# A change to a kernel

A Trainium2 kernel in Tile for eight cores. Each change is traced through the code before it is run; then its result is given, and at the end why.

## The inputs

From the reference program:

~~~python
kernel_name = 'mk_conv_preact_d2_conv_nchw512_ab1c07'
_drawn_inputs = setup_float32
def setup_float32(seed: int = 0):
    np.random.seed(seed)
    _w = jnp.asarray
    def _rec_inputs():
        import jax
        import jax.numpy as jnp
        _gk = jax.random.key(0)
        x = -0.0002928 + 1 * jax.random.normal(jax.random.fold_in(_gk, 1), (8, 512, 32, 32), jnp.float32)
        return x
    x = _rec_inputs()
    def _L0_conv_setup():
        import jax, jax.numpy as jnp
        import numpy as np
        DIM = 512
        NUM_HEADS = 8
        KEY_DIM = 64
        VALUE_DIM = 64
        key = jax.random.key(0)
        k1, k2, k3, k4, k5 = jax.random.split(key, 5)
        s = DIM ** (-0.5)
        x = jax.random.normal(k1, (8, DIM, 32, 32), dtype=jnp.float32)
        query_proj = jax.random.normal(k2, (NUM_HEADS, KEY_DIM, DIM), dtype=jnp.float32) * s
        key_proj = jax.random.normal(k3, (DIM, KEY_DIM), dtype=jnp.float32) * s
        value_proj = jax.random.normal(k4, (DIM, VALUE_DIM), dtype=jnp.float32) * s
        out_proj = jax.random.normal(k5, (DIM, NUM_HEADS, VALUE_DIM), dtype=jnp.float32) * s
        return {'x': x, 'query_proj': query_proj, 'key_proj': key_proj, 'value_proj': value_proj, 'out_proj': out_proj}
    _L0_conv_all = _L0_conv_setup()
    _L0_conv_in = {k: v for k, v in _L0_conv_all.items() if k in ('query_proj', 'key_proj', 'value_proj', 'out_proj', )}
    del _L0_conv_all
    def _L1_conv_setup():
        import jax, jax.numpy as jnp
        import numpy as np
        key = jax.random.key(0)
        k1, k2, k3, k4, k5 = jax.random.split(key, 5)
        B, Cin, H, W = (64, 512, 28, 28)
        Cout, Rout, Rin, KH, KW = (512, 128, 128, 3, 3)
        scale = 0.05
        return {'x': jax.random.normal(k1, (B, Cin, H, W), dtype=jnp.float32), 'first_factor': jax.random.normal(k2, (Rin, Cin), dtype=jnp.float32) * scale, 'core_tensor': jax.random.normal(k3, (Rout, Rin, KH, KW), dtype=jnp.float32) * scale, 'last_factor': jax.random.normal(k4, (Cout, Rout), dtype=jnp.float32) * scale, 'bias': jax.random.normal(k5, (Cout,), dtype=jnp.float32) * scale}
    _L1_conv_all = _L1_conv_setup()
    _L1_conv_in = {k: v for k, v in _L1_conv_all.items() if k in ('first_factor', 'core_tensor', 'last_factor', 'bias', )}
    del _L1_conv_all
    return {
        "x": x,
        "L0_conv_query_proj": _L0_conv_in["query_proj"],
        "L0_conv_key_proj": _L0_conv_in["key_proj"],
        "L0_conv_value_proj": _L0_conv_in["value_proj"],
        "L0_conv_out_proj": _L0_conv_in["out_proj"],
        "L1_conv_first_factor": _L1_conv_in["first_factor"],
        "L1_conv_core_tensor": _L1_conv_in["core_tensor"],
        "L1_conv_last_factor": _L1_conv_in["last_factor"],
        "L1_conv_bias": _L1_conv_in["bias"],
    }
def setup_float32(seed=0):
    import zlib
    import numpy as np
    out = dict(_drawn_inputs(seed))
    spreads = {}
    factors = {}
    for name, (base, spread) in spreads.items():
        noise = np.random.default_rng([zlib.crc32(name.encode()), seed]).standard_normal(out[name].shape)
        drawn = base * np.exp(spread * noise) if base else spread * noise
        out[name] = jnp.asarray(drawn.astype(out[name].dtype))
    for name, factor in factors.items():
        out[name] = (out[name] * factor).astype(out[name].dtype)
    return out
def setup_inputs():
    return {k: jnp.asarray(v).astype(jnp.bfloat16) for k, v in setup_float32(0).items()}
~~~

## The kernel

This version passes the check below.

~~~python
import numpy as np
from contextlib import ExitStack
import ml_dtypes
import concourse.bass as bass
import concourse.tile as tile
from concourse import mybir
from concourse.libnrt import (
    PhysicalAddress,
    get_dma_mask_from_physical,
    logical_to_physical_core_id,
)
F32 = mybir.dt.float32
BF16 = mybir.dt.bfloat16
ACT = mybir.ActivationFunctionType
ALU = mybir.AluOpType
def input_shard_spec():
    return {"x": (("core_a", "core_b", "hbm"), None, None, None)}
def kernel(tc: tile.TileContext, ins: dict, outs: list) -> None:
    nc = tc.nc
    out = outs[0]
    x = ins["x"][0].rearrange("(t p) h w -> p t (h w)", p=128)
    wq = ins["L0_conv_query_proj"].rearrange("h k d -> (h k) d").rearrange("(c p) d -> p c d", p=128)
    wk = ins["L0_conv_key_proj"].rearrange("(t p) k -> p t k", p=128)
    wv = ins["L0_conv_value_proj"].rearrange("(t p) k -> p t k", p=128)
    wo = ins["L0_conv_out_proj"].rearrange("d h v -> d (h v)").rearrange("(t p) e -> p t e", p=128)
    ff = ins["L1_conv_first_factor"]
    core = ins["L1_conv_core_tensor"].rearrange("p q a b -> p q (a b)")
    lf = ins["L1_conv_last_factor"].rearrange("(t p) r -> p t r", p=128)
    bias = ins["L1_conv_bias"].rearrange("(t p) -> p t", p=128)
    ident_np = np.eye(128, dtype=np.float32).astype(ml_dtypes.bfloat16)
    group_np = np.kron(np.eye(8), np.full((16, 16), 1.0 / 16)).astype(np.float32)
    ident_d = nc.inline_tensor(ident_np, name="ident_c")
    group_d = nc.inline_tensor(group_np, name="group_c")
    with (
        tc.tile_pool(name="const", bufs=1) as cp,
        tc.tile_pool(name="pp", bufs=3) as pp,
        tc.tile_pool(name="small", bufs=4) as sp,
        tc.tile_pool(name="psM", bufs=2, space=bass.MemoryType.PSUM) as psM,
        ExitStack() as tail_pools,
    ):
        loop_pools = ExitStack()
        psS = loop_pools.enter_context(tc.tile_pool(name="psS", bufs=2, space=bass.MemoryType.PSUM))
        psO = loop_pools.enter_context(tc.tile_pool(name="psO", bufs=1, space=bass.MemoryType.PSUM))
        fixed = tc.manual_schedule(
            engines={mybir.EngineType.PE, mybir.EngineType.Activation, mybir.EngineType.DVE}
        )
        fixed.__enter__()
        res = cp.tile([128, 8, 4, 4, 256], BF16, name="res")
        collective = tc.collective(replica_groups=[list(range(8))], shared_outs=[res[:]], sems=12)
        cc_ = collective.__enter__()
        x_sb = cp.tile([128, 4, 1024], BF16, name="x_sb")
        for t in (0, 2):
            nc.sync.dma_start(out=x_sb[:, t, :], in_=x[:, t, :])
            nc.scalar.dma_start(out=x_sb[:, t + 1, :], in_=x[:, t + 1, :])
        nc.scalar.preload_act_table_set("natural_log_exp_and_others")
        group = cp.tile([128, 128], F32, name="group")
        nc.sync.dma_start(out=group[:], in_=group_d[:, :])
        ident = cp.tile([128, 128], BF16, name="ident")
        nc.sync.dma_start(out=ident[:], in_=ident_d[:, :])
        wq_n = cp.tile([128, 4, 512], BF16, name="wq_n")
        for cols in (slice(0, 256), slice(256, 512)):
            nc.sync.dma_start(out=wq_n[:, :, cols], in_=wq[:, :, cols])
        wkk = cp.tile([128, 4, 128], BF16, name="wkk")
        nc.sync.dma_start(out=wkk[:, :, 0:64], in_=wk)
        wv_n = cp.tile([128, 4, 64], BF16, name="wv_n")
        nc.sync.dma_start(out=wv_n[:], in_=wv)
        wo_n = cp.tile([128, 4, 512], BF16, name="wo_n")
        nc.sync.dma_start(out=wo_n[:], in_=wo)
        ff_n = cp.tile([128, 512], BF16, name="ff_n")
        nc.sync.dma_start(out=ff_n[:], in_=ff[:, :])
        lf_n = cp.tile([128, 4, 128], BF16, name="lf_n")
        nc.sync.dma_start(out=lf_n[:], in_=lf)
        core_n = cp.tile([128, 128, 9], BF16, name="core_n")
        nc.sync.dma_start(out=core_n[:], in_=core)
        bias_b = cp.tile([128, 4], BF16, name="bias_b")
        with nc.allow_non_contiguous_dma(reason="512 bias words"):
            nc.sync.dma_start(out=bias_b[:], in_=bias)
        warm = cp.tile([128, 512], BF16, name="warm")
        nc.vector.memset(warm[:], 0.0)
        pw = psM.tile([128, 512], F32, name="pw", tag="m")
        def keep_warm(k):
            for _ in range(k):
                nc.tensor.matmul(pw[:], lhsT=warm[:, 0:128], rhs=warm[:], start=True, stop=True)
        eps = cp.tile([128, 1], F32, name="eps")
        nc.vector.memset(eps[:], 1e-5)
        v_sb = cp.tile([128, 8, 65], BF16, name="v_sb")
        nc.gpsimd.memset(v_sb[:, :, 64:65], 1.0)
        half_group = cp.tile([128, 128], F32, name="half_group")
        nc.gpsimd.tensor_scalar(out=half_group[:], in0=group[:], scalar1=0.5, scalar2=None, op0=ALU.mult)
        part_group = cp.tile([128, 128], F32, name="part_group")
        nc.gpsimd.tensor_scalar(out=part_group[:], in0=group[:], scalar1=0.625, scalar2=None, op0=ALU.mult)
        rpad = cp.tile([128, 34, 34], BF16, name="rpad")
        nc.gpsimd.memset(rpad[:], 0.0)
        nc.gpsimd.tensor_copy(out=wkk[:, :, 64:128], in_=wkk[:, :, 0:64])
        bias_sb = cp.tile([128, 4], F32, name="bias_sb")
        nc.gpsimd.tensor_copy(out=bias_sb[:], in_=bias_b[:])
        def stats_dve(st, pieces, name):
            bn = sp.tile([128, len(pieces), 6], F32, name="bn_" + name)
            for j, piece in enumerate(pieces):
                nc.vector.bn_stats(out=bn[:, j, :], in_=piece)
            nc.vector.bn_aggr(out=st, in_=bn[:])
            nc.vector.scalar_tensor_tensor(
                out=st[:, 1:2], in0=st[:, 0:1], scalar=st[:, 0:1], in1=st[:, 1:2], op0=ALU.mult, op1=ALU.add
            )
        def stats_act(st, src, copy, name):
            junk = pp.tile([128, 1024], BF16, name="junk", bufs=2)
            n = src.shape[-1]
            nc.scalar.activation(
                out=junk[:, 0:n], in_=src, func=ACT.Square, scale=1.0 / 32.0, accum_out=st[:, 1:2]
            )
            if copy is None:
                junk = pp.tile([128, 1024], BF16, name="junk", bufs=2)
                nc.scalar.activation(
                    out=junk[:, 0:n], in_=src, func=ACT.Copy, scale=1.0 / 1024.0, accum_out=st[:, 0:1]
                )
            else:
                nc.scalar.activation(out=copy, in_=src, func=ACT.Copy, accum_out=st[:, 0:1])
        def moments(mean, var, ps):
            nc.vector.tensor_scalar(
                out=var, in0=ps[:, 0:1], scalar1=ps[:, 0:1], scalar2=ps[:, 1:2], op0=ALU.mult, op1=ALU.subtract
            )
            nc.vector.tensor_copy(out=mean, in_=ps[:, 0:1])
        def variance(ps, k, name):
            mean = sp.tile([128, k], F32, name="mean_" + name)
            var = sp.tile([128, k], F32, name="var_" + name)
            if k == 1:
                moments(mean[:], var[:], ps[:, 0, :])
            else:
                nc.vector.tensor_copy(out=mean[:], in_=ps[:, :, 0])
                nc.vector.tensor_tensor(out=var[:], in0=mean[:], in1=mean[:], op=ALU.mult)
                nc.vector.tensor_tensor(out=var[:], in0=var[:], in1=ps[:, :, 1], op=ALU.subtract)
            return mean, var
        def inverse_deviation(var, k, name):
            scale = sp.tile([128, k], F32, name="scale_" + name)
            nc.scalar.activation(out=scale[:], in_=var[:], func=ACT.Ln, scale=-1.0, bias=eps[:])
            nc.scalar.activation(out=scale[:], in_=scale[:], func=ACT.Exp, scale=-0.5)
            return scale
        def normalise(out, src, mean, scale):
            nc.vector.tensor_scalar(out=out, in0=src, scalar1=mean, scalar2=scale, op0=ALU.subtract, op1=ALU.mult)
        stats1 = cp.tile([128, 4, 2], F32, name="stats1")
        stats1b = cp.tile([128, 2], F32, name="stats1b")
        stats_act(stats1[:, 1, :], x_sb[:, 1, :], None, "a")
        stats_act(stats1b, x_sb[:, 3, 640:1024], None, "a")
        bn1 = [sp.tile([128, 2, 6], F32, name="bn1") for _ in range(3)]
        def gather_stats(t, bn):
            for j in range(2):
                nc.vector.bn_stats(out=bn[:, j, :], in_=x_sb[:, t, j * 512:min((j + 1) * 512, 640 if t == 3 else 1024)])
        def finish_stats(ts):
            for t in ts:
                nc.vector.bn_aggr(out=stats1[:, t, :], in_=bn1[(0, 2, 3).index(t)][:])
            for t in ts:
                nc.vector.scalar_tensor_tensor(
                    out=stats1[:, t, 1:2], in0=stats1[:, t, 0:1], scalar=stats1[:, t, 0:1], in1=stats1[:, t, 1:2],
                    op0=ALU.mult, op1=ALU.add,
                )
        gather_stats(0, bn1[0])
        finish_stats((0,))
        gather_stats(2, bn1[1])
        gather_stats(3, bn1[2])
        finish_stats((2, 3))
        wqT = cp.tile([128, 4, 512], BF16, name="wqT")
        woT = cp.tile([128, 4, 512], BF16, name="woT")
        factorsT = cp.tile([128, 8, 128], BF16, name="factorsT")
        coreT = cp.tile([128, 9, 128], BF16, name="coreT")
        keep_warm(17)
        pq16 = psS.tile([128, 4, 512], BF16, name="ps")
        def transpose_wq(t):
            for c in range(4):
                nc.tensor.transpose(pq16[:, t, c * 128:(c + 1) * 128], wq_n[:, c, t * 128:(t + 1) * 128], ident[:])
        for t in range(2):
            transpose_wq(t)
        ps1 = psM.tile([128, 4, 2], F32, name="ps1", tag="m")
        nc.tensor.matmul(ps1[:, 0:3, :], lhsT=group[:], rhs=stats1[:, 0:3, :], start=True, stop=True)
        nc.tensor.matmul(ps1[:, 3, :], lhsT=group[:], rhs=stats1b[:], start=True, stop=False)
        nc.tensor.matmul(ps1[:, 3, :], lhsT=part_group[:], rhs=stats1[:, 3, :], start=False, stop=True)
        for t in range(2):
            nc.scalar.copy(out=wqT[:, t, :], in_=pq16[:, t, :])
        mean1, var1 = variance(ps1, 4, "a")
        scale1 = inverse_deviation(var1, 4, "a")
        for t in range(2, 4):
            transpose_wq(t)
        nc.scalar.copy(out=wqT[:, 2:4, :], in_=pq16[:, 2:4, :])
        keep_warm(1)
        xn = cp.tile([128, 4, 1024], BF16, name="xn")
        def normalise_x(cols, ts=range(4)):
            for t in ts:
                normalise(xn[:, t, cols], x_sb[:, t, cols], mean1[:, t:t + 1], scale1[:, t:t + 1])
        normalise_x(slice(0, 256))
        normalise_x(slice(256, 512))
        ones = cp.tile([128, 1], F32, name="ones")
        nc.gpsimd.memset(ones[:], 1.0)
        good = cp.tile([128, 2, 4], F32, name="good")
        nc.gpsimd.memset(good[:], 0.0)
        kk = cp.tile([128, 1024], BF16, name="kk")
        q_sb = cp.tile([128, 4, 1024], BF16, name="q_sb")
        shift = cp.tile([128, 1], F32, name="shift")
        mean_x = sp.tile([128, 4], F32, name="mean_x")
        nc.gpsimd.tensor_copy(out=mean_x[:, 0:3], in_=stats1[:, 0:3, 0])
        nc.gpsimd.tensor_scalar(
            out=mean_x[:, 3:4], in0=stats1[:, 3, 0:1], scalar1=0.625, scalar2=stats1b[:, 0:1], op0=ALU.mult, op1=ALU.add
        )
        nc.gpsimd.tensor_tensor(out=mean_x[:], in0=mean_x[:], in1=mean1[:], op=ALU.subtract)
        mean_xn = sp.tile([128, 4], BF16, name="mean_xn")
        nc.gpsimd.tensor_tensor(out=mean_xn[:], in0=mean_x[:], in1=scale1[:], op=ALU.mult)
        early = psS.tile([128, 256], F32, name="ps")
        def project_key_mean():
            pm = psO.tile([128, 1], F32, name="pm", tag="po")
            for t in range(4):
                nc.tensor.matmul(
                    pm[:], lhsT=wkk[:, t, :], rhs=mean_xn[:, t:t + 1], start=t == 0, stop=t == 3
                )
            nc.scalar.activation(out=shift[:], in_=pm[:], func=ACT.Copy, scale=-1.0)
        def project_k(first, end):
            pk = psM.tile([128, end - first], F32, name="pk", tag="m")
            for t in range(4):
                nc.tensor.matmul(pk[:], lhsT=wkk[:, t, :], rhs=xn[:, t, first:end], start=t == 0, stop=t == 3)
                if t < 3:
                    yield
            nc.vector.tensor_scalar(out=kk[:, first:end], in0=pk[:], scalar1=shift[:], scalar2=None, op0=ALU.add)
        def project_q_pair(g, u):
            pq = psM.tile([128, 2, 256], F32, name="pq", tag="m")
            cols = slice(u * 256, (u + 1) * 256)
            for i in range(2):
                for t in range(4):
                    c = 2 * g + i
                    nc.tensor.matmul(
                        pq[:, i, :], lhsT=wqT[:, t, c * 128:(c + 1) * 128], rhs=xn[:, t, cols],
                        start=t == 0, stop=t == 3,
                    )
                    if t % 2 == 1 and (i, t) != (1, 3):
                        yield
            nc.vector.tensor_copy(out=q_sb[:, 2 * g:2 * g + 2, cols], in_=pq[:])
        def project_q_quarter(u):
            pair = [psM.tile([128, 2, 256], F32, name="pair", tag="m") for _ in range(2)]
            cols = slice(u * 256, (u + 1) * 256)
            for half in range(2):
                for g in range(2):
                    for t in range(4):
                        for r in range(2):
                            i = half ^ r
                            rows = slice(r * 64, (r + 1) * 64)
                            nc.tensor.matmul(
                                pair[i][:, g, :], lhsT=wqT[rows, t, (2 * g + i) * 128:(2 * g + i + 1) * 128],
                                rhs=xn[rows, t, cols], start=half == 0 and g == 0 and t == 0,
                                stop=half == 1 and g == 1 and t == 3, skip_group_check=True,
                            )
                    if half == 1:
                        for i in range(2):
                            nc.vector.tensor_copy(out=q_sb[:, 2 * g + i, cols], in_=pair[i][:, g, :])
                    yield
        def project_first():
            pk = psM.tile([128, 256], F32, name="pk", tag="m")
            pq = [psM.tile([128, 256], F32, name="pq0", tag="m"), early]
            for t in range(4):
                nc.tensor.matmul(pk[:], lhsT=wkk[:, t, :], rhs=xn[:, t, 0:256], start=t == 0, stop=t == 3)
                for c in range(2):
                    nc.tensor.matmul(
                        pq[c][:], lhsT=wqT[:, t, c * 128:(c + 1) * 128], rhs=xn[:, t, 0:256], start=t == 0, stop=t == 3
                    )
            nc.scalar.activation(out=kk[:, 0:128], in_=pk[:, 0:128], func=ACT.Identity, bias=shift[:])
            nc.scalar.copy(out=q_sb[:, 0, 0:256], in_=pq[0][:])
            nc.scalar.activation(out=kk[:, 128:256], in_=pk[:, 128:256], func=ACT.Identity, bias=shift[:])
            nc.vector.tensor_copy(out=q_sb[:, 1, 0:256], in_=pq[1][:])
        def project_v(half):
            pv = psM.tile([128, 4, 64], F32, name="pv", tag="m")
            for i in range(4):
                m = half * 4 + i
                for t in range(4):
                    nc.tensor.matmul(
                        pv[:, i, :], lhsT=xn[:, t, m * 128:(m + 1) * 128], rhs=wv_n[:, t, :],
                        start=t == 0, stop=t == 3,
                    )
                if i == 1:
                    yield
            nc.vector.tensor_copy(out=v_sb[:, half * 4:half * 4 + 4, 0:64], in_=pv[:])
        def run(gen):
            for _ in gen:
                pass
        def turn_weights(turned, parts):
            pt = psM.tile([128, len(parts), 128], BF16, name="ptw", tag="m")
            for t, part in enumerate(parts):
                nc.tensor.transpose(pt[:, t, :], part, ident[:])
                if t == 3 and len(parts) > 4:
                    yield
            nc.vector.tensor_copy(out=turned, in_=pt[:])
        x1 = cp.tile([128, 4, 1024], BF16, name="x1")
        xn2 = cp.tile([128, 4, 1024], BF16, name="xn2")
        stats2 = cp.tile([128, 4, 2], F32, name="stats2")
        steps = [(u, g, m) for u in range(4) for g in range(2) for m in range(8)]
        scores = {}
        now = 0
        def emit_scores(s):
            u, g, m = s
            ps = psS.tile([128, 2, 512], F32, name="ps")
            for cc in range(2):
                for e in range(2):
                    nc.tensor.matmul(
                        ps[:, e, cc * 256:(cc + 1) * 256],
                        lhsT=kk[e * 64:(e + 1) * 64, m * 128:(m + 1) * 128],
                        rhs=q_sb[e * 64:(e + 1) * 64, 2 * g + cc, u * 256:(u + 1) * 256], start=True, stop=True,
                    )
            scores[s] = ps
        def transpose_o(quad):
            u, g = divmod(quad, 2)
            if g == 0:
                turned_o[u] = pp.tile([128, 4, 256], BF16, name="oT", bufs=2)
            pt = psO.tile([128, 2, 1024], BF16, name="pto", tag="po")
            for i in range(4):
                nc.tensor.transpose(
                    pt[:, 0, i * 128:(i + 1) * 128], quad_out[quad][:, i].rearrange("p e v -> p (e v)"), ident[:]
                )
            nc.vector.tensor_copy(
                out=turned_o[u][:, 2 * g:2 * g + 2, :].rearrange("p c n -> p (c n)"), in_=pt[:, 0, 0:512]
            )
            if quad in (1, 2):
                turn_wo((quad + 1,), pt[:, 1:2, 0:512])
        def paired(left, right, k):
            pair = [psM.tile([128, 512], F32, name="pair", tag="m") for _ in range(2)]
            for half in range(2):
                for c in range(k):
                    for r in range(2):
                        i = half ^ r
                        rows = slice(r * 64, (r + 1) * 64)
                        nc.tensor.matmul(
                            pair[i][:], lhsT=left(i, c, rows), rhs=right(i, c, rows),
                            start=half == 0 and c == 0, stop=half == 1 and c == k - 1, skip_group_check=True,
                        )
                    if (half, c) != (1, k - 1):
                        yield
            return pair
        def project_q_rows(c0):
            pair = yield from paired(
                lambda i, t, rows: wqT[rows, t, (c0 + i) * 128:(c0 + i + 1) * 128],
                lambda i, t, rows: xn[rows, t, 512:1024], 4,
            )
            for i in range(2):
                nc.vector.tensor_copy(out=q_sb[:, c0 + i, 512:1024], in_=pair[i][:])
        def project_out(u):
            oT = turned_o[u]
            pair = yield from paired(
                lambda i, c, rows: oT[rows, c, i::2], lambda i, c, rows: woT[rows, c, :], 4
            )
            for i in range(2):
                cols = slice(i * 512, (i + 1) * 512)
                nc.vector.tensor_tensor(out=x1[:, u, cols], in0=pair[i][:], in1=x_sb[:, u, cols], op=ALU.add)
            if u < 2:
                x1_stats(u)
        def x1_stats(u):
            stats_dve(stats2[:, u, :], [x1[:, u, 0:512], x1[:, u, 512:1024]], "b")
        mean01 = cp.tile([128, 2], F32, name="mean01")
        var01 = cp.tile([128, 2], F32, name="var01")
        def moments2(u):
            ps = psM.tile([128, 2], F32, name="ps2", tag="m")
            nc.tensor.matmul(ps[:], lhsT=group[:], rhs=stats2[:, u, :], start=True, stop=True)
            moments(mean01[:, u:u + 1], var01[:, u:u + 1], ps)
            return
            yield
        queue = []
        side = {}
        turned_o = {}
        ended = [-1, -1]
        def add_extra(gen, ready, soft, hard=10000):
            queue.append([False, ready, soft, hard, gen])
        def run_extras(n, budget):
            while queue:
                due = any(item[3] <= n for item in queue)
                if budget <= 0 and not due:
                    return
                items = [item for item in queue if item[0]]
                if not items:
                    items = [item for item in queue if item[1] <= n]
                    if not due and ended[-2] >= n:
                        return
                if not items:
                    return
                item = min(items, key=lambda it: (it[3] > n, it[2]))
                item[0] = True
                budget -= 1
                if next(item[4], "end") == "end":
                    queue.remove(item)
                    ended.append(n)
        project_key_mean()
        project_first()
        normalise_x(slice(512, 1024), (0,))
        emit_scores(steps[0])
        run(project_k(256, 512))
        normalise_x(slice(512, 1024), (1, 2, 3))
        emit_scores(steps[1])
        later_keys = project_k(512, 1024)
        for _ in range(2):
            next(later_keys)
        add_extra(later_keys, 0, 0, 0)
        add_extra(project_q_pair(1, 0), 0, 3, 4)
        add_extra(project_v(0), 0, 5, 5)
        add_extra(project_v(1), 0, 6, 6)
        add_extra(turn_weights(factorsT[:], [ff_n[:, t * 128:(t + 1) * 128] for t in range(4)]
                               + [lf_n[:, t, :] for t in range(4)]), 49, 49)
        add_extra(turn_weights(coreT[:, 0:5, :], [core_n[:, :, i] for i in range(5)]), 49, 50)
        add_extra(turn_weights(coreT[:, 5:9, :], [core_n[:, :, i] for i in range(5, 9)]), 49, 51)
        for u in range(2):
            add_extra(moments2(u), 49, 52 + u)
        def turn_wo(cs, pt):
            for k, c in enumerate(cs):
                for t in range(4):
                    nc.tensor.transpose(
                        pt[:, k, t * 128:(t + 1) * 128], wo_n[:, t, c * 128:(c + 1) * 128], ident[:]
                    )
            nc.vector.tensor_copy(out=woT[:, cs[0]:cs[-1] + 1, :], in_=pt[:, 0:len(cs), :])
        row_extras = {}
        for at, make in ((17, lambda: project_q_rows(0)), (25, lambda: project_q_rows(2)),
                         (33, lambda: project_out(0)), (41, lambda: project_out(1)), (57, lambda: project_out(2))):
            last = at == 57
            for offset, count in (((0, 2), (1, 2)) if last else ((0, 2), (1, 2), (4, 3), (5, 1))):
                row_extras[at + offset] = (at, make, count)
        for at in (9, 10, 13, 14):
            row_extras[at] = (9, lambda: project_q_quarter(1), 1)
        row_gens = {}
        outputs = {}
        def divide(po, o_sb, first, count):
            po4 = po[:, :, 0:260].rearrange("p e (i v) -> p e i v", v=65)
            nc.vector.tensor_tensor(
                out=o_sb[:, first:first + count].rearrange("p i e v -> p e i v"),
                in0=po4[:, :, first:first + count, 0:64],
                in1=rec_of[id(po)][:, :, first:first + count].unsqueeze(3).to_broadcast([128, 2, count, 64]),
                op=ALU.mult,
            )
        rec_of = {}
        quad_out = []
        def reciprocals(po):
            po4 = po[:, :, 0:260].rearrange("p e (i v) -> p e i v", v=65)
            rec = sp.tile([128, 2, 4], F32, name="rec")
            nc.vector.reciprocal(out=rec[:], in_=po4[:, :, :, 64])
            rec_of[id(po)] = rec
        def count_good(po):
            po4 = po[:, :, 0:260].rearrange("p e (i v) -> p e i v", v=65)
            nc.vector.scalar_tensor_tensor(
                out=good[:], in0=po4[:, :, :, 64], scalar=1e30, in1=good[:], op0=ALU.is_le, op1=ALU.add
            )
        def finish_quad(u, g, n):
            po = outputs.pop((u, g))
            reciprocals(po)
            o_sb = pp.tile([128, 4, 2, 64], BF16, name="o_sb", bufs=4)
            divide(po, o_sb, 0, 4)
            count_good(po)
            quad_out.append(o_sb)
        def accumulate(step, half, p, first, last):
            u, g, m = step
            if first:
                outputs[u, g] = psO.tile([128, 2, 512], F32, name="po")
            po = outputs[u, g]
            for i in range(4):
                for r in range(2):
                    e = half ^ r
                    rows = slice(r * 64, (r + 1) * 64)
                    nc.tensor.matmul(
                        po[:, e, i * 65:(i + 1) * 65], lhsT=p[rows, e, i * 128:(i + 1) * 128], rhs=v_sb[rows, m, :],
                        start=first and i == 0, stop=last and i == 3, skip_group_check=True,
                    )
        def accumulate_whole(step, p):
            u, g, m = step
            if m == 0:
                outputs[u, g] = psO.tile([128, 2, 512], F32, name="po")
            po = outputs[u, g]
            for e in range(2):
                for i in range(4):
                    nc.tensor.matmul(
                        po[:, e, i * 65:(i + 1) * 65], lhsT=p[:, e, i * 128:(i + 1) * 128], rhs=v_sb[:, m, :],
                        start=m == 0 and i == 0, stop=m == 7 and i == 3, skip_group_check=True,
                    )
        halved = 7
        plan = {}
        for quad in range(8):
            base = 8 * quad
            own = steps[base:base + 8]
            if quad < halved:
                first = quad % 2
                order = [(base + 7, first, range(0, 4)), (base + 8, first, range(4, 8)),
                         (base + 11, 1 - first, range(0, 4)), (base + 12, 1 - first, range(4, 8))]
                for phase, half, ms in order:
                    plan.setdefault(phase, []).extend((own[m], half) for m in ms)
            else:
                for m in range(8):
                    plan.setdefault(base + max(m, 6), []).append((own[m], None))
        extra_pieces = {0: 2, 1: 2, 2: 1, 3: 2, 4: 2, 6: 1, 49: 2, 50: 2, 53: 2, 54: 1}
        probs = {}
        for n in range(len(steps)):
            now = n
            s = steps[n]
            p = pp.tile([128, 2, 512], BF16, name="p", bufs=14)
            nc.scalar.activation(out=p[:], in_=scores.pop(s)[:], func=ACT.Exp)
            probs[s] = p
            for fn in side.pop(n, ()):
                fn()
            if n + 2 < len(steps):
                emit_scores(steps[n + 2])
            if n == 61:
                for _ in range(4):
                    next(row_gens[57], None)
                oT = pp.tile([128, 4, 256], BF16, name="oT", bufs=2)
            if n == 62:
                pt = psS.tile([128, 2, 1024], BF16, name="ps")
                for i in range(4):
                    nc.tensor.transpose(
                        pt[:, 0, i * 128:(i + 1) * 128], quad_out[-1][:, i].rearrange("p e v -> p (e v)"), ident[:]
                    )
            for step, half in plan.get(n, ()):
                u, g, m = step
                if half is None:
                    accumulate_whole(step, probs.pop(step))
                    finished = m == 7
                else:
                    second = half != (2 * u + g) % 2
                    accumulate(step, half, probs[step], m == 0 and not second, m == 7 and second)
                    if second:
                        probs.pop(step)
                    finished = m == 7 and second
                if finished and n < len(steps) - 1:
                    finish_quad(u, g, n)
            if n % 8 == 6 and 14 <= n < 62:
                transpose_o(n // 8 - 1)
            if n == 5:
                turn_wo((0, 1), psO.tile([128, 2, 512], BF16, name="ptwo", tag="po"))
            run_extras(n, extra_pieces.get(n, 0))
            if n in row_extras:
                at, make, count = row_extras[n]
                if at == n:
                    row_gens[at] = make()
                for _ in range(count):
                    next(row_gens[at], None)
        nc.scalar.copy(out=oT[:, 0:2, :].rearrange("p c n -> p (c n)"), in_=pt[:, 0, 0:512])
        px3 = [psM.tile([128, 512], F32, name="px3", tag="m") for _ in range(2)]
        for par in range(2):
            nc.tensor.matmul(
                px3[par][:], lhsT=ident[:], rhs=x_sb[:, 3, par * 512:(par + 1) * 512], start=True, stop=False
            )
        assert not queue and not probs and not side
        stats2b = sp.tile([128, 2], F32, name="stats2b")
        stats_act(stats2b[:], x1[:, 2, 0:512], None, "u")
        stats_dve(stats2[:, 2, :], [x1[:, 2, 512:1024]], "u")
        scale01 = inverse_deviation(var01, 2, "p")
        po = outputs.pop((3, 1))
        reciprocals(po)
        o_sb = pp.tile([128, 4, 2, 64], BF16, name="o_sb", bufs=4)
        divide(po, o_sb, 0, 2)
        count_good(po)
        divide(po, o_sb, 2, 2)
        loop_pools.close()
        psT = tail_pools.enter_context(tc.tile_pool(name="psT", bufs=4, space=bass.MemoryType.PSUM))
        def bank(dtype=F32):
            return psT.tile([128, 2048 // mybir.dt.size(dtype)], dtype, name="bank")
        def r_part(pr, j, t):
            nc.tensor.matmul(
                pr[j][:], lhsT=factorsT[:, t, :], rhs=xn2[:, t, j * 512:(j + 1) * 512], start=t == 0, stop=t in (1, 3),
                skip_group_check=t >= 2,
            )
        def keep_warm_late(k):
            dummy = bank()
            for _ in range(k):
                nc.tensor.matmul(dummy[:], lhsT=warm[:, 0:128], rhs=warm[:], start=True, stop=True)
        def out_part(par, c):
            nc.tensor.matmul(px3[par][:], lhsT=oT[:, c, par::2], rhs=woT[:, c, :], start=False, stop=c == 3)
        def group_mean(pairs, name):
            ps = bank()
            for i, (weights, st) in enumerate(pairs):
                nc.tensor.matmul(ps[:, 0:2], lhsT=weights[:], rhs=st, start=i == 0, stop=i == len(pairs) - 1)
            return variance(ps[:, 0:2].unsqueeze(1), 1, name)
        for c in range(2):
            out_part(0, c)
        ps_good = bank()
        nc.tensor.matmul(ps_good[0:1, 0:8], lhsT=ones[:], rhs=good[:].rearrange("p e i -> p (e i)"), start=True, stop=True)
        rows_good = sp.tile([1, 1], F32, name="rows_good")
        nc.vector.tensor_reduce(out=rows_good[:], in_=ps_good[0:1, 0:8], axis=mybir.AxisListType.X, op=ALU.add)
        unsafe = cp.tile([1, 1], mybir.dt.int32, name="unsafe")
        nc.vector.tensor_scalar(out=unsafe[:], in0=rows_good[:], scalar1=8192.0, scalar2=None, op0=ALU.is_lt)
        turned = []
        for cc in range(2):
            turned.append(bank(BF16))
            for i in range(2):
                nc.tensor.transpose(
                    turned[cc][:, i * 128:(i + 1) * 128],
                    o_sb[:, cc * 2 + i, :, :].rearrange("p e v -> p (e v)"), ident[:]
                )
        for c in range(2):
            out_part(1, c)
        nc.scalar.copy(out=oT[:, 2, :], in_=turned[0][:, 0:256])
        nc.vector.tensor_copy(out=oT[:, 3, :], in_=turned[1][:, 0:256])
        for u in range(2):
            normalise(xn2[:, u, :], x1[:, u, :], mean01[:, u:u + 1], scale01[:, u:u + 1])
        for par in range(2):
            for c in (2, 3):
                out_part(par, c)
        redo = nc.values_load(unsafe[0:1, 0:1], min_val=0, max_val=1)
        tail_a = sp.tile([128, 2], F32, name="tail_a")
        tail_b = sp.tile([128, 2], F32, name="tail_b")
        stats_act(tail_a, px3[0][:], None, "t")
        bn_t = sp.tile([128, 6], F32, name="bn_t")
        nc.vector.bn_stats(out=bn_t[:], in_=px3[1][:])
        mean_2, var_2 = group_mean([(group, stats2b[:]), (half_group, stats2[:, 2, :])], "u")
        nc.vector.bn_aggr(out=tail_b[:], in_=bn_t[:])
        nc.vector.scalar_tensor_tensor(
            out=tail_b[:, 1:2], in0=tail_b[:, 0:1], scalar=tail_b[:, 0:1], in1=tail_b[:, 1:2],
            op0=ALU.mult, op1=ALU.add,
        )
        scale_2 = inverse_deviation(var_2, 1, "u")
        pr = [psT.tile([128, 512], F32, name="pr", bufs=2) for _ in range(2)]
        for j in range(2):
            r_part(pr, j, 0)
        normalise(xn2[:, 2, :], x1[:, 2, :], mean_2[:, 0:1], scale_2[:, 0:1])
        mean2, var2 = group_mean([(group, tail_a[:]), (half_group, tail_b[:])], "t")
        nc.scalar.copy(out=x1[:, 3, 0:512], in_=px3[0][:])
        for j in range(2):
            r_part(pr, j, 1)
        keep_warm_late(2)
        y_sb = cp.tile([128, 1024], BF16, name="y_sb")
        mine = [cp.tile([128, 4, 256], BF16, name=f"mine{k}") for k in range(4)]
        def residual(k):
            pz = [bank(), bank()]
            for d in range(4):
                nc.tensor.matmul(
                    pz[d // 2][:, (d % 2) * 256:(d % 2 + 1) * 256], lhsT=ident[:],
                    rhs=x1[:, d, k * 256:(k + 1) * 256], start=d % 2 == 0, stop=False, skip_group_check=True,
                )
            return pz
        def convolve(k):
            py = psM.tile([128, 256], F32, name="py", tag="m")
            for a in range(9):
                dy, dx = a // 3, a % 3
                nc.tensor.matmul(
                    py[:], lhsT=coreT[:, a, :], rhs=rpad[:, 8 * k + dy:8 * k + dy + 8, dx:dx + 32],
                    start=a == 0, stop=a == 8,
                )
            nc.scalar.copy(out=y_sb[:, k * 256:(k + 1) * 256], in_=py[:])
        def last_factor(k, pz):
            for d in (0, 2, 1, 3):
                part = pz[d // 2][:, (d % 2) * 256:(d % 2 + 1) * 256]
                nc.tensor.matmul(
                    part, lhsT=factorsT[:, 4 + d, :], rhs=y_sb[:, k * 256:(k + 1) * 256], start=False,
                    stop=d % 2 == 1, skip_group_check=True,
                )
            for d in range(4):
                part = pz[d // 2][:, (d % 2) * 256:(d % 2 + 1) * 256]
                if d < 2:
                    nc.vector.tensor_scalar(
                        out=mine[k][:, d, :], in0=part, scalar1=bias_sb[:, d:d + 1], scalar2=None, op0=ALU.add
                    )
                else:
                    nc.scalar.activation(out=mine[k][:, d, :], in_=part, func=ACT.Identity, bias=bias_sb[:, d:d + 1])
        def factored_convolution(pr):
            scale2 = inverse_deviation(var2, 1, "t")
            for j in range(2):
                cols = slice(j * 512, (j + 1) * 512)
                source = x1[:, 3, cols] if j == 0 else px3[1][:]
                normalise(xn2[:, 3, cols], source, mean2[:, 0:1], scale2[:, 0:1])
                r_part(pr, j, 2)
                r_part(pr, j, 3)
            for rows in (slice(0, 10), slice(10, 16)):
                nc.scalar.copy(
                    out=rpad[:, rows.start + 1:rows.stop + 1, 1:33],
                    in_=pr[0][:].rearrange("p (a b) -> p a b", b=32)[:, rows],
                )
            nc.vector.tensor_copy(out=rpad[:, 17:33, 1:33], in_=pr[1][:].rearrange("p (a b) -> p a b", b=32))
            nc.vector.tensor_copy(out=x1[:, 3, 512:1024], in_=px3[1][:])
            for k in range(4):
                convolve(k)
                pz = residual(k)
                last_factor(k, pz)
        fixed.__exit__(None, None, None)
        with tc.If(redo != 0, preferred_fallthrough_block=False):
            with tc.For_i(0, 4096, 128) as at:
                q_rows = pp.tile([128, 128], BF16, name="q_rows", bufs=1)
                nc.vector.tensor_copy(out=q_rows[:], in_=q_sb[:].rearrange("p c n -> p (c n)")[:, bass.ds(at, 128)])
                o_rows = pp.tile([128, 2, 64], BF16, name="o_rows", bufs=1)
                for e in range(2):
                    rows = slice(e * 64, e * 64 + 64)
                    halves = [bank(), bank()]
                    top = sp.tile([128, 3], F32, name="top")
                    for j in range(2):
                        nc.tensor.matmul(
                            halves[j][:], lhsT=q_rows[rows, :], rhs=kk[rows, j * 512:(j + 1) * 512],
                            start=True, stop=True,
                        )
                        nc.vector.tensor_reduce(
                            out=top[:, j:j + 1], in_=halves[j][:], axis=mybir.AxisListType.X, op=ALU.max
                        )
                    nc.vector.tensor_scalar(
                        out=top[:, 2:3], in0=top[:, 0:1], scalar1=top[:, 1:2], scalar2=-1.0, op0=ALU.max, op1=ALU.mult
                    )
                    p_row = pp.tile([128, 1024], BF16, name="p_row", bufs=1)
                    for j in range(2):
                        nc.scalar.activation(
                            out=p_row[:, j * 512:(j + 1) * 512], in_=halves[j][:], func=ACT.Exp, bias=top[:, 2:3]
                        )
                    turned_p = bank(BF16)
                    for m in range(8):
                        nc.tensor.transpose(
                            turned_p[:, m * 128:(m + 1) * 128], p_row[:, m * 128:(m + 1) * 128], ident[:]
                        )
                    p_col = pp.tile([128, 1024], BF16, name="p_col", bufs=1)
                    nc.vector.tensor_copy(out=p_col[:], in_=turned_p[:])
                    po_row = bank()
                    for m in range(8):
                        nc.tensor.matmul(
                            po_row[:, 0:65], lhsT=p_col[:, m * 128:(m + 1) * 128], rhs=v_sb[:, m, :],
                            start=m == 0, stop=m == 7,
                        )
                    rec_row = sp.tile([128, 1], F32, name="rec_row")
                    nc.vector.reciprocal(out=rec_row[:], in_=po_row[:, 64:65])
                    nc.vector.tensor_scalar(
                        out=o_rows[:, e, :], in0=po_row[:, 0:64], scalar1=rec_row[:, 0:1], scalar2=None, op0=ALU.mult
                    )
                turned_o = bank(BF16)
                nc.tensor.transpose(turned_o[:, 0:128], o_rows[:].rearrange("p e v -> p (e v)"), ident[:])
                nc.vector.tensor_copy(
                    out=xn[:].rearrange("p c n -> p (c n)")[:, bass.ds(at, 128)], in_=turned_o[:, 0:128]
                )
            for u in range(4):
                for par in range(2):
                    px = px3[par] if u == 3 else bank()
                    cols = slice(par * 512, (par + 1) * 512)
                    if u == 3:
                        nc.tensor.matmul(px[:], lhsT=ident[:], rhs=x_sb[:, u, cols], start=True, stop=False)
                    for c in range(4):
                        nc.tensor.matmul(
                            px[:], lhsT=xn[:, c, u * 256 + par:(u + 1) * 256:2], rhs=woT[:, c, :],
                            start=c == 0 and u < 3, stop=c == 3,
                        )
                    if u == 3:
                        nc.vector.tensor_copy(out=x1[:, u, cols], in_=px[:])
                    else:
                        nc.vector.tensor_tensor(out=x1[:, u, cols], in0=px[:], in1=x_sb[:, u, cols], op=ALU.add)
                stats_dve(stats2[:, u, :], [x1[:, u, 0:512], x1[:, u, 512:1024]], "b")
                mean_f, var_f = group_mean([(group, stats2[:, u, :])], "f")
                if u == 3:
                    nc.vector.tensor_copy(out=mean2[:], in_=mean_f[:])
                    nc.vector.tensor_copy(out=var2[:], in_=var_f[:])
                    continue
                scale_f = inverse_deviation(var_f, 1, "f")
                normalise(xn2[:, u, :], x1[:, u, :], mean_f[:, 0:1], scale_f[:, 0:1])
            for t in range(2):
                r_part(pr, 0, t)
                r_part(pr, 1, t)
        fixed = tc.manual_schedule(
            engines={mybir.EngineType.PE, mybir.EngineType.Activation, mybir.EngineType.DVE}
        )
        fixed.__enter__()
        factored_convolution(pr)
        fixed.__exit__(None, None, None)
        groups = {"own": ((1,), 4), "across": ((4, 5), 4), "beside": ((2, 3), 2), "corner": ((6, 7), 2)}
        sems = {}
        for g, (_, waits) in groups.items():
            for w in range(waits):
                sems[g, w] = cc_.sems[len(sems)]
        group_of = {r: g for g, (ranks, _) in groups.items() for r in ranks}
        for k in range(4):
            for arm in tc.SwitchCoreId([mybir.EngineType.Pool, mybir.EngineType.SP], n=256):
                rank = arm.logical % 8
                base = arm.logical - rank
                phys0 = logical_to_physical_core_id(base, arm.node_id_4)
                if rank:
                    pa = PhysicalAddress.from_phys(phys0)
                    g = group_of[rank]
                    cc_.remote_dma(
                        res[:, rank, k], mine[k][:], remote_sem=sems[g, k * groups[g][1] // 4], pid=pa.pnc,
                        routing_id=pa.rid, dma_engine_mask=get_dma_mask_from_physical(arm.pa.phys, phys0),
                    )
                    continue
                def store(engine, r, first, count, src):
                    engine.dma_start(
                        out=out[r, :, 8 * first:8 * (first + count)].rearrange(
                            "(d p) (k h) w -> p k d (h w)", p=128, k=count
                        ) if count > 1 else out[r, :, 8 * first:8 * first + 8].rearrange(
                            "(d p) h w -> p d (h w)", p=128
                        ),
                        in_=src,
                    )
                def receive(engine, g, w):
                    ranks, waits = groups[g]
                    count = sum(
                        get_dma_mask_from_physical(
                            logical_to_physical_core_id(base + r, arm.node_id_4), phys0
                        ).bit_count()
                        for r in ranks
                    )
                    n = 4 // waits
                    cc_.wait_inc(sems[g, w], n * count, acquire=[res[:, ranks[0]:ranks[-1] + 1, w * n:(w + 1) * n]])
                    for r in ranks:
                        for i in range(w * n, (w + 1) * n):
                            store(engine, r, i, 1, res[:, r, i])
                if k == 0:
                    cc_.wait_entry_barrier(synchronizes=[res[:]])
                store(nc.sync, 0, k, 1, mine[k][:])
                if k == 1:
                    receive(nc.sync, "own", 0)
                    receive(nc.sync, "own", 1)
                    receive(nc.sync, "across", 0)
                if k == 2:
                    receive(nc.sync, "own", 2)
                    receive(nc.sync, "across", 1)
                if k == 3:
                    receive(nc.gpsimd, "beside", 0)
                    receive(nc.sync, "own", 3)
                    receive(nc.gpsimd, "corner", 0)
                    receive(nc.sync, "across", 2)
                    receive(nc.sync, "across", 3)
                    receive(nc.sync, "beside", 1)
                    receive(nc.sync, "corner", 1)
        collective.__exit__(None, None, None)
~~~

## The check

Each version is built for the chip and then run in the instruction-level simulator with its race detector on. The run must end, and the outputs must be finite and agree with the reference within bounds. A version can fail by a data race, a semaphore race, a deadlock, NaN or inf, wrong values, a read of memory that it has not written, or a refusal by the build. The simulator fills memory that was never written with NaN and refuses most reads of bytes that still belong to an earlier tile. Tile gives a tile its slot at its first write; tiles of one tag take their slots in the order in which the code first writes them, while other ready work may be reordered; a deadlock over slots is found when the kernel is built. The race detector takes semaphore waits and drains, with what follows from them, as order. Queue order serves between TensorE's matmuls and transposes, except in the row-tile case below; on another engine it does not order a compute instruction's write after an earlier compute instruction's read, whatever the distance. It also counts as data races, when nothing orders them, two engines on one PSUM bank and 32-partition quadrant, reads included; two matmuls from different row tiles of one tiling mode into one bank and quadrant; and two Pool instructions in which different Q7 cores both read or both write the same 16 partitions, the cores being counted from each operand's start partition. A wait on an engine's compute instruction covers its earlier compute instructions. Most reads of SBUF or PSUM bytes last written under another tensor's name are refused, padding included.

## Change 1, to the kernel above

~~~diff
--- before.py
+++ after.py
@@ -381,11 +381,10 @@
                     ended.append(n)
         project_key_mean()
         project_first()
-        normalise_x(slice(512, 1024), (0,))
+        normalise_x(slice(512, 1024))
         emit_scores(steps[0])
+        emit_scores(steps[1])
         run(project_k(256, 512))
-        normalise_x(slice(512, 1024), (1, 2, 3))
-        emit_scores(steps[1])
         later_keys = project_k(512, 1024)
         for _ in range(2):
             next(later_keys)
@@ -412,7 +411,7 @@
             last = at == 57
             for offset, count in (((0, 2), (1, 2)) if last else ((0, 2), (1, 2), (4, 3), (5, 1))):
                 row_extras[at + offset] = (at, make, count)
-        for at in (9, 10, 13, 14):
+        for at in (9, 10, 11, 13):
             row_extras[at] = (9, lambda: project_q_quarter(1), 1)
         row_gens = {}
         outputs = {}
~~~

### Trace

1. Hunks.
 - Hunk A: `normalise_x(slice(512, 1024), (0,))` becomes one call over all four `t`, placed before `emit_scores(steps[0])`. `emit_scores(steps[1])` moves ahead of `run(project_k(256, 512))`. Touched: `xn` columns 512:1024, `kk`, `q_sb`, the psS tag `ps`, the psM tag `m`, and DVE and PE order.
 - Hunk B: `project_q_quarter(1)` is stepped at n = 9, 10, 11, 13 instead of 9, 10, 13, 14. Touched: the two psM `pair` tiles, `q_sb[:, :, 256:512]`, and PE order against the score and `po` matmuls.

2. Hunk A, data. `steps[1]` is (0, 0, 1), so its scores read `kk[..., 128:256]` and `q_sb[..., 0:2, 0:256]`. `project_first` writes `kk[:, 128:256]` on ACT, `q_sb[:, 0, 0:256]` on ACT and `q_sb[:, 1, 0:256]` on DVE. All three are written before the call; `project_k(256, 512)` supplies only `kk[:, 256:512]`, which is first needed by m = 2. Every operand has a writer.

3. Hunk A, slots. psS has two slots, first written in the order pq16, early, scores 0, scores 1. Scores 0 takes pq16's slot once the `wqT` copies have read it. Scores 1 takes early's slot after the DVE copy `q_sb[:, 1, 0:256]`. That copy precedes the four normalisations on DVE, and scores 0 needs it too. Could there be a cycle? The copy waits only on `early` matmuls, which sit ahead on PE. `project_k`'s `pk` needs a psM slot read out by ACT or DVE work already emitted. No cycle results, and the extra normalisations only delay the `kk[:, 256:512]` addition.

4. Hunk B, generator. Piece 1 (n = 9) is half 0, g 0; piece 2 (n = 10) is half 0, g 1; piece 3 (now n = 11) is half 1, g 0 plus its copies; piece 4 (now n = 13) is half 1, g 1 plus copies. Scores for step 16 (u = 1, g = 0) are emitted at n = 14 and read `q_sb[:, 0:2, 256:512]`, written by piece 3. Step 24 is emitted at n = 22, after piece 4. Both values arrive in time. No other psM tile starts between n = 9 and 13: the early extras end by 6 and the rest are ready at 49. Slots close as well.

5. Hunk B, banks. With `i = half ^ r` and `rows = slice(r * 64, (r + 1) * 64)`, half 0 sends rows 0:64 to `pair[0]` and rows 64:128 to `pair[1]`. Half 1 swaps: rows 0:64 go to `pair[1]`, rows 64:128 to `pair[0]`. Each tile is 2 KiB, one bank, and the output covers all four quadrants. Piece 3 therefore writes the same banks from the other row tile. The Trainium skill's PSUM page says different row tiles may not access one bank at the same time, and that software must ensure it. Queue order does not serve here, so does a wait on another engine separate piece 2 from piece 3?

6. Waits on PE between them, at n = 11. `emit_scores(steps[13])` reuses the psS slot of scores 11 and so waits for exp 11. Exp 11 waits for scores 11, emitted at n = 9 by `emit_scores(steps[n + 2])`, before that trip's row extras. The chain covers PE only up to scores 11: neither piece 1 (later in n = 9) nor piece 2 (n = 10) lies under it.

7. Other possible closers at n = 11. `plan[11]` holds quad 0's second half for m 0..3, whose operands are `p` of steps 0 to 3 and `v_sb`; its `po` tile already holds its slot. `p` has 14 buffers, so exp 11 does not wait on a PE release. The DVE copies of `pair` come after piece 3's matmuls. `transpose_o` starts at n = 14 and quad 0 finishes at n = 12. Nothing printed makes PE wait on anything that waited for piece 2.

8. The former spacing for comparison. At n = 13, scores 15 wait for exp 13, which waits for scores 13, emitted at n = 11, after piece 2. That closed the swap. At n = 12 the chain would reach scores 12, emitted at n = 10 before piece 2, which is still short. The same three-trip gap appears in the `po` phases (`base + 8` to `base + 11`) and in offsets 1 to 4 of `row_extras`.

9. Could Tile add the wait? Its bank tracking gives two TensorE instructions queue order only, which excludes row tiles. Both halves write the same two `pair` tiles, so no new tile or release intervenes. The pair is left unordered.

10. Weighing. Hunk A holds. Hunk B leaves matmuls of different row tiles into one bank and quadrant without order, on `pair[0]` and `pair[1]`, on every schedule because PE order is fixed. The forecast is a data race at the n = 11 piece; no build fault or wrong index was found ahead of it.

Verdict before the run: it fails with a data race (chance of passing: 5 in 100).

### Result

The version failed with a data race.

~~~text
concourse.bass_interp.WorkerRaceCondition: Worker process crashed during simulation: 1 (exit code 1), 2 (exit code 1), 3 (exit code 1), 4 (exit code 1), 5 (exit code 1), 6 (exit code 1), 7 (exit code 1), 8 (exit code 1)
Worker 1 raised bass_rust.PsumBankConflict: PSUM bank conflict (core 0): PE WRITE(pair_510) and the earlier PE WRITE(pair_510) both use PSUM bank 0, partitions 0-31, and nothing orders them: the earlier instruction is PE instruction #479 and engine PE is only synchronized with PE instructions through #439. PSUM collision: two Tensor Engine matmuls from different row tiles (stationary operands at SBUF partitions 64 and 0, tiling mode 64x128) write the same PSUM bank quadrant (partitions 0-127 and 0-127) without ordering. The PE array runs different row tiles of one tiling mode concurrently; on  [cut]
Prior Instruction I-533 :  PE Matmult out=[dt.float32@pair_510_set+256:[[512, 128], [1, 256]]] in=[dt.bfloat16@xn_240_set+265472:[[4096, 64], [1, 256]], dt.bfloat16@wqT_186_set+132992:[[2048, 64], [1, 128]]] start_tensor_calc=False stop_tensor_calc=False tile_size=(64, 128) tile_position=(64, 0) ldweights=False  layer=timed_kernel
Current Instruction I-573 :  PE Matmult out=[dt.float32@pair_510_set:[[512, 128], [1, 256]]] in=[dt.bfloat16@xn_240_set+256:[[4096, 64], [1, 256]], dt.bfloat16@wqT_186_set+128:[[2048, 64], [1, 128]]] start_tensor_calc=False stop_tensor_calc=False tile_size=(64, 128) tile_position=(0, 0) ldweights=False  layer=timed_kernel
Prior Instruction Traceback:
File "kernel.py", line 528, in kernel
next(row_gens[at], None)
File "kernel.py", line 242, in project_q_quarter
nc.tensor.matmul(
~~~

## Trying a fix

Steps 5 to 8 found this. I-533 is `half` 0, `g` 1, at +256 of `pair_510`, position (64, 0); I-573 is `half` 1, `g` 0, position (0, 0). PE is synchronized only through #439, short of #479. The swap needs three trips after piece 2.

~~~diff
--- before.py
+++ after.py
@@ -412,6 +412,6 @@
             for offset, count in (((0, 2), (1, 2)) if last else ((0, 2), (1, 2), (4, 3), (5, 1))):
                 row_extras[at + offset] = (at, make, count)
-        for at in (9, 10, 11, 13):
-            row_extras[at] = (9, lambda: project_q_quarter(1), 1)
+        for at in (8, 9, 12, 13):
+            row_extras[at] = (8, lambda: project_q_quarter(1), 1)
         row_gens = {}
         outputs = {}
~~~

At n = 12, scores 14 wait for exp 12, which waits for scores 12, emitted at n = 10 after piece 2 at n = 9. Both half 0 pieces are then covered, and the last piece stays at n = 13. The key 8 starts the generator; no other row extra uses 8, and the early psM work ends at n = 6. The remaining risk is a fault in hunk A that this race hid. Chance of passing: 91 in 100.

The patched version passed the check.

The run confirms that moving pieces 1 and 2 to n = 8 and 9 and piece 3 to n = 12 removes the race in the simulator; the patched version was not run on a chip. The patch cures the fault through a wait that already exists. It gives up piece 3 at n = 11 and keeps the last piece at n = 13. Hunk A passed together with this patch, which does not prove it alone. The code shows no further place to mend.

## Why change 1 failed

The deciding rule is on the Trainium skill's PSUM page: matmuls from different row tiles of one tiling mode may not use one bank and quadrant unless something beyond queue order separates them.

In the passing kernel piece 3 ran at n = 13, behind exp 13 and scores 13, which were emitted after piece 2.

Harm on a chip is unclear (not run): the page calls such overlap an error, but the TensorE page has matmuls complete in order, and 36 matmuls lie between.

The trace in hindsight. Steps 5 and 6 decided it and hold: the swap of row halves, then the finding that the exp 11 chain stops at scores 11. Step 8's remark that n = 12 is still short holds for piece 2 at n = 10; the patched version may use n = 12 because piece 2 moves to n = 9. Step 9 asked whether Tile would add a wait; the conflict shows that it did not. The patched version keeps hunk A and passes, which agrees with steps 2 and 3.

To carry over. When pieces of a matmul group that swaps row tiles on one PSUM bank are rescheduled, find the PE wait between the swapped pieces and trace which earlier PE instruction it covers. Here the exp chain behind the scores at trip n covers PE only through the scores emitted at trip n − 2, before that trip's own extras.
